# A change to a kernel

A Trainium2 kernel in raw Bass. Each change is traced through the code before it is run; then its result is given, and at the end why.

## The inputs

From the reference program:

~~~python
kernel_name = 'mk_metaformer_d2_conv_nchw256_r4_a414dd'
~~~

The reference program's inputs, by name, type and shape:

~~~text
x: float32 [8, 64, 16, 16]
L0_conv_w_off: float32 [27, 64, 3, 3]
L0_conv_b_off: float32 [27]
L0_conv_w: float32 [64, 64, 3, 3]
L0_conv_b: float32 [64]
L0_conv_gamma: float32 [64]
L0_conv_beta: float32 [64]
L0_conv_run_mean: float32 [64]
L0_conv_run_var: float32 [64]
L0_ffn_U_i: float32 [64, 64]
L0_ffn_V_i: float32 [64, 64]
L0_ffn_b_i: float32 [64]
L0_ffn_U_f: float32 [64, 64]
L0_ffn_V_f: float32 [64, 64]
L0_ffn_b_f: float32 [64]
L0_ffn_U_c: float32 [64, 64]
L0_ffn_V_c: float32 [64, 64]
L0_ffn_b_c: float32 [64]
L0_ffn_U_o: float32 [64, 64]
L0_ffn_V_o: float32 [64, 64]
L0_ffn_b_o: float32 [64]
L1_conv_offset_w: float32 [27, 64, 3, 3]
L1_conv_offset_b: float32 [27]
L1_conv_dcn_w: float32 [64, 64, 3, 3]
L1_ffn_router_w: float32 [8, 64]
L1_ffn_w1: float32 [8, 682, 64]
L1_ffn_w2: float32 [8, 64, 682]
L1_ffn_w3: float32 [8, 682, 64]
~~~

## The kernel

This version passes the check below.

~~~python
from contextlib import ExitStack
import concourse.bass as bass
from concourse import mybir
F32 = mybir.dt.float32
BF16 = mybir.dt.bfloat16
ALU = mybir.AluOpType
ACT = mybir.ActivationFunctionType
AX = mybir.AxisListType
B, C, H, W = 8, 64, 16, 16
T = H * W
BQ = B // 2
COLS = BQ * T
P = 2 * C
TAPS = 9
OFF = 3 * TAPS
PW = W + 2
PADN = PW * PW
NP = 6
KG = 3
MATS = 2 * TAPS * 2
TG = 4
NG = MATS // TG
LAG = 2
RING = 3
SLOTS = 2 * W
E = 8
HID = 682
HT = -(-HID // 128)
HP = HT * 128
NCH = 4
CH = B * T // NCH
JJ = CH // 128
def build(nc, x, consts, conv_w, conv_b, sample_w, bn, lstm_u, lstm_v, lstm_b, router, w13, w2, out):
    with ExitStack() as ctx:
        def sb(name, shape, dt=F32):
            return ctx.enter_context(nc.sbuf_tensor(name, shape, dt))
        def sem(name):
            return ctx.enter_context(nc.semaphore(name))
        bank = [ctx.enter_context(nc.psum_tensor(f"bank{i}", [P, 512], F32)) for i in range(8)]
        tent_c = sb("tent_c", [P, 2, 2, TAPS, 16])
        ident = sb("ident", [P, P])
        mean_w = sb("mean_w", [P, P])
        rank_c = sb("rank_c", [P, E])
        xs = sb("xs", [P, COLS])
        xn = sb("xn", [P, COLS + T])
        xc = sb("xc", [P, COLS])
        sq = sb("sq", [P, COLS])
        pad = [sb(f"pad{p}", [P, PADN]) for p in range(2)]
        convw = [sb(f"convw{l}", [P, 2, NP, OFF]) for l in range(2)]
        convb = sb("convb", [OFF, 2])
        samw = [sb(f"samw{l}", [P, 2, TAPS * C]) for l in range(2)]
        bnp = sb("bnp", [P, 6])
        bnw = sb("bnw", [P, 6])
        om = sb("om", [OFF, T])
        omt = [sb(f"omt{p}", [P, 2, OFF]) for p in range(2)]
        sig = [sb(f"sig{p}", [P, 2, TAPS]) for p in range(2)]
        dist = sb("dist", [P, 2, 2 * TAPS, 16])
        ndist = sb("ndist", [P, 2, 2 * TAPS, 16])
        tent = [sb(f"tent{p}", [P, 2, 2 * TAPS, 16]) for p in range(2)]
        tentx = [sb(f"tentx{p}", [P, 2, TAPS, 16]) for p in range(2)]
        st = [sb(f"st{p}", [P, 2, TAPS, 256]) for p in range(2)]
        smat = sb("smat", [P, RING, TG, 128])
        zw = [sb(f"zw{p}", [P, 2, TAPS * C]) for p in range(2)]
        osb = sb("osb", [P, 2, 2, C])
        ores = sb("ores", [P, T])
        lu = sb("lu", [P, 2, 192])
        lv = sb("lv", [C, 192])
        lb = sb("lb", [1, 192])
        ones = sb("ones", [1, 128])
        hr = sb("hr", [C, SLOTS, B])
        cand = sb("cand", [C, B, 2])
        og = sb("og", [C, B])
        hup = sb("hup", [P, 2, BQ, W])
        rw = sb("rw", [P, 2 * E])
        stage = sb("stage", [P, 2, 2 * HP])
        resid = sb("resid", [P, 2 * HP])
        wa = sb("wa", [P, E, 2 * HP], BF16)
        wb = sb("wb", [P, E, 2 * HP], BF16)
        wc = sb("wc", [P, E, 2 * HP], BF16)
        w2s = sb("w2s", [P, E, HT, C])
        def over(t, at, shape, dt=F32):
            n = 1
            for s in shape[1:]:
                n *= s
            flat = t.rearrange("p a b c -> p (a b c)")
            if dt == BF16:
                return flat[:, at:at + n // 2].bitcast(BF16)
            return flat[:, at:at + n]
        epsc = sb("epsc", [P, 2])
        st0, st1 = st[0][:, :, :, :], st[1][:, :, :, :]
        r12 = over(st0, 0, [P, 2 * COLS], BF16)
        r13 = over(st0, 1024, [P, 2 * COLS], BF16)
        x1 = over(st0, 2048, [P, COLS], BF16)
        x2 = over(st0, 2560, [P, COLS], BF16)
        x3 = over(st0, 3072, [P, COLS], BF16)
        acc = over(st1, 0, [P, 1024]).rearrange("p (j h c) -> p j h c", j=8, h=2)
        silu = over(st1, 1024, [P, 1024]).rearrange("p (u n) -> p u n", u=2)
        hid = over(st1, 2048, [P, 1536]).rearrange("p (u n) -> p u n", u=3)
        gt = over(st1, 3584, [P, 1024]).rearrange("p (k g e) -> p k g e", k=8, e=E)
        spare = smat[:, :, :, :].rearrange("p a b c -> p (a b c)")
        small = spare[:, 0:128].rearrange("p (k g) -> p k g", k=8)
        g1 = spare[:, 128:256].rearrange("p (j h e) -> p j h e", j=8, h=2)
        ge = spare[:, 256:272].rearrange("p (j h) -> p j h", j=8)
        S = {}
        def s(name):
            if name not in S:
                S[name] = sem(name)
            return S[name]
        for l in range(2):
            for n in ("pad_main", "pad_shift", "conv_done", "om_sb", "omt_ps", "omt_sb", "z_ps", "z_act",
                      "z_dve", "sig", "tent", "st_ready", "tr_done", "tr_copied", "sz_done",
                      "dist", "ndist", "tents", "osb", "out_ps", "out_sb", "res"):
                s(f"c{l}_{n}")
        for l in range(4):
            for n in ("mean", "xc", "sq", "var", "sd", "rs", "xn"):
                s(f"n{l}_{n}")
        for n in ("ld_const", "ld_x", "ld_conv", "ld_lstm", "ld_w2", "zero", "bn_a", "bn_d", "g_a", "g_b", "split_up", "tick", "tick_d", "g_c", "m_ge", "m_sm", "stage_in0", "stage_in1",
                  "split", "split_done", "l_x", "l_gi", "l_o", "l_act", "l_oact", "l_c", "l_tc", "l_h", "l_hc",
                  "l_up", "l_res", "l_init", "m_parts", "m_rep", "m_log", "m_max", "m_exp", "m_g", "m_acc0",
                  "m_h", "m_silu", "m_hid", "m_y", "m_acc", "m_tr", "m_out", "st_out"):
            s(n)
        def pixels(t, p0, p1, b4):
            return t[p0:p1, bass.ts(b4, T)]
        block = ctx.enter_context(nc.Block())
        @block.sync
        def _(sp):
            sp.dma_start(xs[0:C, :].rearrange("c (b t) -> c b t", b=BQ), x[0]).then_inc(s("ld_x"), 16)
            sp.dma_start(xs[C:P, :].rearrange("c (b t) -> c b t", b=BQ), x[1]).then_inc(s("ld_x"), 16)
            sp.dma_start(mean_w[:, :], consts[:, 0:P]).then_inc(s("ld_const"), 16)
            sp.dma_start(ident[:, :], consts[:, P:2 * P]).then_inc(s("ld_const"), 16)
            sp.dma_start(rank_c[:, :], consts[:, 2 * P:2 * P + E]).then_inc(s("ld_const"), 16)
            sp.dma_start(tent_c[:, :, :, :, :].rearrange("p a b c d -> p (a b c d)"),
                         consts[:, 2 * P + E:]).then_inc(s("ld_const"), 16)
            def load_expert(e, q):
                for hf in range(2):
                    sp.dma_start(stage[hf * C:hf * C + C, q, :], w13[e]).then_inc(s(f"stage_in{q}"), 16)
            load_expert(0, 0)
            load_expert(1, 1)
            with sp.Fori(1, E // 2) as i:
                for q in range(2):
                    sp.wait_ge(s("split"), 2 * i + q - 1)
                    load_expert(2 * i + q, q)
            for q in range(2):
                sp.wait_ge(s("m_out"), q + 1)
                for hf in range(2):
                    sp.dma_start(out[hf][:, 2 * q:2 * q + 2, :],
                                 xs[hf * C:hf * C + C, q * 512:q * 512 + 512]
                                 .rearrange("c (b t) -> c b t", b=2)).then_inc(s("st_out"), 16)
            sp.wait_ge(s("st_out"), 64)
        @block.tensor
        def _(pe):
            def norm(l, ready):
                for wait_sem, v in ready:
                    pe.wait_ge(s(wait_sem), v)
                for j in range(2):
                    nc.tensor.matmul(bank[j][:, :], mean_w[:, :], xs[:, j * 512:j * 512 + 512],
                                     start=True, stop=True).then_inc(s(f"n{l}_mean"), 1)
                for j in range(2):
                    pe.wait_ge(s(f"n{l}_sq"), j + 1)
                    nc.tensor.matmul(bank[2 + j][:, :], mean_w[:, :], sq[:, j * 512:j * 512 + 512],
                                     start=True, stop=True).then_inc(s(f"n{l}_var"), 1)
            def conv(l):
                c = f"c{l}_"
                pe.sem_inc(s(c + "tr_done"), 1 + NG)
                pe.sem_inc(s(c + "sz_done"), 1)
                pe.sem_inc(s(c + "out_ps"), 1)
                def offsets(m, p):
                    pe.wait_ge(s(c + "pad_main"), 2 * m + 2)
                    pe.wait_ge(s(c + "pad_shift"), m + 1)
                    pe.wait_ge(s(c + "omt_sb"), m)
                    img = pad[p][:, :].rearrange("p (y x) -> p y x", x=PW)
                    for j in range(NP):
                        ky, kx = j // 2, 2 * (j % 2)
                        mm = nc.tensor.matmul(bank[0][0:OFF, 0:T], convw[l][:, p, j, :],
                                              img[:, ky:ky + H, kx:kx + W], start=(j == 0), stop=(j == NP - 1))
                    mm.then_inc(s(c + "conv_done"), 1)
                    def taps(half):
                        pe.wait_ge(s(c + "z_act"), 2 * m + half)
                        pe.wait_ge(s(c + "z_dve"), 2 * m + half)
                        src = sq[:, p * T + half * 128:p * T + half * 128 + 128]
                        for j in range(2):
                            mm = nc.tensor.matmul(bank[1 + j][:, 0:288], src,
                                                  samw[l][:, p, j * 288:j * 288 + 288], start=True, stop=True)
                            mm.then_inc(s(c + "z_ps"), 1)
                    taps(0)
                    pe.wait_ge(s("ld_const"), 64)
                    pe.wait_ge(s(c + "om_sb"), m + 1)
                    for t in range(2):
                        mm = nc.tensor.transpose(bank[0][:, 256 + t * OFF:256 + (t + 1) * OFF],
                                                 om[:, t * 128:t * 128 + 128], ident[0:OFF, 0:OFF])
                    mm.then_inc(s(c + "omt_ps"), 1)
                    taps(1)
                def sample(m, p):
                    for g in range(NG + LAG):
                        if g < NG:
                            last = TG * g + TG - 1
                            pe.wait_ge(s(c + "st_ready"), 1 + 6 * m + last // (2 * KG) + 1)
                            if g >= RING:
                                pe.wait_ge(s(c + "tr_copied"), 1 + NG * m + g - RING + 1)
                            else:
                                pe.wait_ge(s(c + "tr_copied"), 1 + NG * m)
                            for k in range(TG):
                                t, tap, half = (TG * g + k) // 18, (TG * g + k) % 18 // 2, k % 2
                                mm = nc.tensor.transpose(bank[3 + g % RING][:, k * 128:k * 128 + 128],
                                                         st[p][:, t, tap, half * 128:half * 128 + 128], ident[:, :])
                            mm.then_inc(s(c + "tr_done"), 1)
                        if g >= LAG:
                            h = g - LAG
                            pe.wait_ge(s(c + "tr_copied"), 1 + NG * m + h + 1)
                            if h == 0:
                                pe.wait_ge(s(c + "z_act"), 2 * m + 2)
                                pe.wait_ge(s(c + "z_dve"), 2 * m + 2)
                            for k in range(TG):
                                a = TG * h + k
                                t, tap, half = a // 18, a % 18 // 2, k % 2
                                mm = nc.tensor.matmul(bank[6][:, (2 * p + t) * C:(2 * p + t + 1) * C],
                                                      smat[:, h % RING, k, :],
                                                      zw[p][:, half, tap * C:tap * C + C],
                                                      start=(p == 0 and a == 0), stop=(a % 18 == 17),
                                                      skip_group_check=True)
                            mm.then_inc(s(c + "sz_done"), 1)
                def turn(i):
                    pe.wait_ge(s(c + "osb"), i + 1)
                    pe.wait_ge(s(c + "out_sb"), 1 + i)
                    for t in range(2):
                        mm = nc.tensor.transpose(bank[7][:, t * 128:t * 128 + 128],
                                                 osb[:, t, :, :].rearrange("p h c -> p (h c)"), ident[:, :])
                    mm.then_inc(s(c + "out_ps"), 1)
                def pair(i, last):
                    offsets(2 * i + 1, 1)
                    sample(2 * i, 0)
                    if not last:
                        offsets(2 * i + 2, 0)
                    sample(2 * i + 1, 1)
                    turn(i)
                offsets(0, 0)
                with pe.Fori(0, BQ - 1) as i:
                    pair(i, False)
                pair(BQ - 1, True)
            pe.wait_ge(s("ld_const"), 64)
            norm(0, [("ld_x", 32)])
            pe.wait_ge(s("ld_conv"), 16 * 5)
            pe.wait_ge(s("n0_xn"), 2)
            conv(0)
            norm(1, [("c0_res", 1 + BQ)])
            pe.wait_ge(s("ld_lstm"), 16 * 3)
            pe.wait_ge(s("n1_xn"), 2)
            pe.wait_ge(s("l_init"), 4)
            def gates_x(r, q):
                for (bk, lo, m) in ((bank[q], 0, 128), (bank[2 + q], 128, C)):
                    nc.tensor.matmul(bk[0:m, 0:128], lb[:, lo:lo + m], ones[:, :],
                                     start=True, stop=False, skip_group_check=True)
                    for hf in range(2):
                        rhs = xn[:, bass.ds(r * W, COLS)].rearrange("p (b t) -> p b t", b=BQ)[:, :, 0:W]
                        nc.tensor.matmul(bk[0:m, hf * C:hf * C + C], lu[:, hf, lo:lo + m], rhs,
                                         start=False, stop=False, skip_group_check=True)
            gates_x(0, 0)
            with pe.Fori(0, H // 2) as i:
                for q in range(2):
                    for t in range(W):
                        slot = q * W + t
                        pe.wait_ge(s("l_h"), SLOTS * i + slot + 1)
                        prev = hr[:, (slot - 1) % SLOTS, :]
                        gi = bank[q][:, 0:128].rearrange("p (b t) -> p t b", t=W)[:, t, :]
                        go = bank[2 + q][0:C, 0:128].rearrange("p (b t) -> p t b", t=W)[:, t, :]
                        nc.tensor.matmul(gi, lv[:, 0:128], prev, start=False, stop=True,
                                         skip_group_check=True).then_inc(s("l_gi"), 1)
                        nc.tensor.matmul(go, lv[:, 128:192], prev, start=False, stop=True,
                                         skip_group_check=True).then_inc(s("l_o"), 1)
                        if t == 4:
                            gates_x(2 * i + q + 1, 1 - q)
            pe.wait_ge(s("ld_w2"), 48)
            norm(2, [("l_res", H + 2)])
            pe.wait_ge(s("n2_xn"), 2)
            conv(1)
            norm(3, [("c1_res", 1 + BQ)])
            pe.wait_ge(s("n3_xn"), 2)
            for j in range(8):
                mm = nc.tensor.matmul(bank[6][:, j * 16:j * 16 + 16], xn[:, j * 128:j * 128 + 128], rw[:, :],
                                      start=(j == 0), stop=True, skip_group_check=True)
            mm.then_inc(s("m_log"), 1)
            pe.wait_ge(s("m_rep"), 8)
            pe.wait_ge(s("split_done"), 1 + E)
            pe.wait_ge(s("split_up"), E)
            pe.wait_ge(s("ld_w2"), 48)
            U = NCH * HT
            with pe.Fori(0, E) as e:
                for u in range(U + 1):
                    if u < U:
                        ch, t = u // HT, u % HT
                        tok = slice(ch * CH, ch * CH + CH)
                        if u >= 2:
                            pe.wait_ge(s("m_hid"), 1 + U * e + u - 1)
                        else:
                            pe.wait_ge(s("m_hid"), 1 + U * e)
                        for k in range(2):
                            col = k * HP + t * 128
                            bk = bank[2 * k + u % 2]
                            nc.tensor.matmul(bk[:, :], wa[:, e, col:col + 128], r12[:, tok], start=True, stop=False)
                            nc.tensor.matmul(bk[:, :], wb[:, e, col:col + 128], r12[:, tok], start=False, stop=False)
                            mm = nc.tensor.matmul(bk[:, :], wc[:, e, col:col + 128], r13[:, tok],
                                                  start=False, stop=True)
                            mm.then_inc(s("m_h"), 1)
                    if u >= 1:
                        v = u - 1
                        ch, t = v // HT, v % HT
                        pe.wait_ge(s("m_hid"), 1 + U * e + v + 1)
                        if t == 0:
                            if ch >= 2:
                                pe.wait_ge(s("m_acc"), 1 + NCH * e + ch - 1)
                            else:
                                pe.wait_ge(s("m_acc"), 1 + NCH * e)
                        for j in range(JJ):
                            mm = nc.tensor.matmul(bank[4 + ch % 2][:, j * C:j * C + C],
                                                  hid[:, v % 3, j * 128:j * 128 + 128], w2s[:, e, t, :],
                                                  start=(t == 0 and j == 0), stop=(t == HT - 1),
                                                  skip_group_check=True)
                        if t == HT - 1:
                            mm.then_inc(s("m_y"), 1)
            pe.wait_ge(s("m_acc"), 1 + NCH * E)
            for j in range(8):
                mm = nc.tensor.transpose(bank[6 + j // 4][:, j % 4 * 128:j % 4 * 128 + 128],
                                         acc[:, j, :, :].rearrange("p h c -> p (h c)"), ident[:, :])
                if j % 4 == 3:
                    mm.then_inc(s("m_tr"), 1)
        @block.scalar
        def _(act):
            act.dma_start(convw[0][:, :, :, :], conv_w[0]).then_inc(s("ld_conv"), 16)
            act.dma_start(convb[:, :], conv_b).then_inc(s("ld_conv"), 16)
            act.dma_start(samw[0][:, :, :], sample_w[0]).then_inc(s("ld_conv"), 16)
            act.dma_start(bnp[:, :], bn).then_inc(s("ld_conv"), 16)
            act.dma_start(convw[1][:, :, :, :], conv_w[1]).then_inc(s("ld_conv"), 16)
            act.dma_start(samw[1][:, :, :], sample_w[1]).then_inc(s("ld_w2"), 16)
            act.dma_start(lu[:, :, :], lstm_u).then_inc(s("ld_lstm"), 16)
            act.dma_start(lv[:, :], lstm_v).then_inc(s("ld_lstm"), 16)
            act.dma_start(lb[:, :], lstm_b).then_inc(s("ld_lstm"), 16)
            act.dma_start(rw[:, :], router).then_inc(s("ld_w2"), 16)
            act.dma_start(w2s[:, :, :, :], w2).then_inc(s("ld_w2"), 16)
            def norm(l, eps):
                for j in range(2):
                    col = slice(j * 512, j * 512 + 512)
                    act.wait_ge(s(f"n{l}_xc"), j + 1)
                    nc.scalar.activation(sq[:, col], xc[:, col], ACT.Square).then_inc(s(f"n{l}_sq"), 1)
                for j in range(2):
                    col = slice(j * 512, j * 512 + 512)
                    act.wait_ge(s(f"n{l}_var"), j + 1)
                    nc.scalar.activation(sq[:, col], bank[2 + j][:, :], ACT.Sqrt,
                                         bias=epsc[:, eps:eps + 1]).then_inc(s(f"n{l}_sd"), 1)
            def conv(l):
                c = f"c{l}_"
                act.sem_inc(s(c + "tr_copied"), 1)
                act.sem_inc(s(c + "out_sb"), 1)
                def shift(m, p, b4):
                    if not (isinstance(m, int) and m == 0):
                        act.wait_ge(s(c + "z_ps"), 4 * (m - 1))
                    act.wait_ge(s(c + "pad_main"), 2 * m + 1)
                    dst = pad[p][C * (1 - p):C * (1 - p) + C, :].rearrange("c (y x) -> c y x", x=PW)
                    nc.scalar.copy(dst[:, 1:1 + H, 0:W],
                                   pixels(xn, C * p, C * p + C, b4).rearrange("c (y x) -> c y x", x=W))\
                        .then_inc(s(c + "pad_shift"), 1)
                def offsets(m, p, b4_next, more=True):
                    act.wait_ge(s(c + "conv_done"), m + 1)
                    nc.scalar.activation(om[:, :], bank[0][0:OFF, 0:T], ACT.Identity,
                                         bias=convb[:, l:l + 1]).then_inc(s(c + "om_sb"), 1)
                    act.wait_ge(s(c + "z_ps"), 4 * m + 1)
                    nc.scalar.copy(zw[p][:, 0, 0:288], bank[1][:, 0:288]).then_inc(s(c + "z_act"), 1)
                    if not (isinstance(m, int) and m == 0):
                        act.wait_ge(s(c + "tent"), 1 + m - 1)
                    act.wait_ge(s(c + "omt_ps"), m + 1)
                    nc.scalar.copy(omt[p][:, :, :].rearrange("p t k -> p (t k)"), bank[0][:, 256:256 + 2 * OFF])\
                        .then_inc(s(c + "omt_sb"), 1)
                    act.wait_ge(s(c + "z_ps"), 4 * m + 3)
                    nc.scalar.copy(zw[p][:, 1, 0:288], bank[1][:, 0:288]).then_inc(s(c + "z_act"), 1)
                    act.wait_ge(s(c + "omt_sb"), m + 1)
                    nc.scalar.activation(sig[p][:, :, :], omt[p][:, :, 2 * TAPS:OFF], ACT.Sigmoid)\
                        .then_inc(s(c + "sig"), 1)
                    if more:
                        shift(m + 1, 1 - p, b4_next)
                def copies(m, p):
                    for g in range(NG):
                        act.wait_ge(s(c + "tr_done"), 1 + NG * (m + 1) + g + 1)
                        act.wait_ge(s(c + "sz_done"), 1 + NG * m + max(g - RING + 1, 0))
                        nc.scalar.copy(smat[:, g % RING, :, :].rearrange("p k n -> p (k n)"),
                                       bank[3 + g % RING][:, :]).then_inc(s(c + "tr_copied"), 1)
                def result(i):
                    act.wait_ge(s(c + "sz_done"), 1 + NG * (2 * i + 2))
                    act.wait_ge(s(c + "out_ps"), 1 + i)
                    nc.scalar.copy(osb[:, :, :, :].rearrange("p t h c -> p h t c"),
                                   bank[6][:, 0:256].rearrange("p (h t c) -> p h t c", h=2, t=2))\
                        .then_inc(s(c + "osb"), 1)
                    act.wait_ge(s(c + "out_ps"), 1 + i + 1)
                    act.wait_ge(s(c + "res"), 1 + i)
                    if l == 0:
                        nc.scalar.activation(ores[:, :], bank[7][:, 0:T], ACT.Relu, scale=bnw[:, 2:3],
                                             bias=bnw[:, 4:5]).then_inc(s(c + "out_sb"), 1)
                    else:
                        nc.scalar.copy(ores[:, :], bank[7][:, 0:T]).then_inc(s(c + "out_sb"), 1)
                def pair(i, last):
                    offsets(2 * i + 1, 1, i + 1, not last)
                    copies(2 * i, 0)
                    if not last:
                        offsets(2 * i + 2, 0, i + 1)
                    copies(2 * i + 1, 1)
                    result(i)
                act.wait_ge(s(f"n{2 * l}_xn"), 2)
                act.wait_ge(s("zero"), 2)
                shift(0, 0, 0)
                offsets(0, 0, 0)
                with act.Fori(0, BQ - 1) as i:
                    pair(i, False)
                pair(BQ - 1, True)
            act.wait_ge(s("zero"), 4)
            norm(0, 0)
            act.wait_ge(s("ld_conv"), 16 * 5)
            nc.scalar.activation(bnw[:, 0:1], bnp[:, 3:4], ACT.Sqrt, bias=epsc[:, 1:2]).then_inc(s("bn_a"), 1)
            act.wait_ge(s("bn_d"), 5)
            conv(0)
            norm(1, 1)
            act.wait_ge(s("l_init"), 4)
            with act.Fori(0, H // 2) as i:
                for q in range(2):
                    for t in range(W):
                        slot = q * W + t
                        gates = bank[q][:, 0:128].rearrange("p (b t) -> p t b", t=W)[:, t, :]
                        gate_o = bank[2 + q][0:C, 0:128].rearrange("p (b t) -> p t b", t=W)[:, t, :]
                        act.wait_ge(s("l_gi"), SLOTS * i + slot + 1)
                        nc.scalar.activation(cand[:, :, 0], gates[0:C, :], ACT.Tanh).then_inc(s("l_act"), 1)
                        nc.scalar.activation(bank[4][0:C, 0:16].rearrange("p (b k) -> p b k", k=2)[:, :, 1],
                                             gates[C:P, :], ACT.Sigmoid).then_inc(s("l_act"), 1)
                        act.wait_ge(s("l_o"), SLOTS * i + slot + 1)
                        nc.scalar.activation(og[:, :], gate_o, ACT.Sigmoid).then_inc(s("l_oact"), 1)
                        act.wait_ge(s("l_c"), SLOTS * i + slot + 1)
                        nc.scalar.activation(bank[6][0:C, 0:B],
                                             bank[5][0:C, 0:16].rearrange("p (b k) -> p b k", k=2)[:, :, 1],
                                             ACT.Tanh).then_inc(s("l_tc"), 1)
                    act.wait_ge(s("l_h"), SLOTS * i + (q + 1) * W + 1)
                    for hf in range(2):
                        nc.scalar.copy(hup[C * hf:C * hf + C, q, :, :],
                                       hr[:, q * W:q * W + W, BQ * hf:BQ * hf + BQ].rearrange("p t b -> p b t"))\
                            .then_inc(s("l_up"), 1)
            norm(2, 0)
            conv(1)
            norm(3, 1)
            act.wait_ge(s("m_max"), 2)
            nc.scalar.activation(gt[:, 0, :, :], gt[:, 1, :, :], ACT.Exp).then_inc(s("m_exp"), 1)
            U = NCH * HT
            with act.Fori(0, E) as e:
                for u in range(U):
                    act.wait_ge(s("m_h"), 2 * U * e + 2 * u + 1)
                    nc.scalar.activation(silu[:, u % 2, :], bank[u % 2][:, :], ACT.Silu)\
                        .then_inc(s("m_silu"), 1)
        @block.gpsimd
        def _(gp):
            for p in range(2):
                nc.gpsimd.memset(pad[p][:, :], 0.0).then_inc(s("zero"), 1)
            nc.gpsimd.memset(epsc[:, 0:1], 1e-6).then_inc(s("zero"), 1)
            nc.gpsimd.memset(epsc[:, 1:2], 1e-5).then_inc(s("zero"), 1)
            def conv(l):
                c = f"c{l}_"
                def split(e, i, q):
                    gp.wait_ge(s(f"stage_in{q}"), 32 * (i + 1))
                    gp.sem_inc(s("tick"), 1)
                    nc.gpsimd.tensor_copy(wa[:, e, :], stage[:, q, :]).then_inc(s("g_a"), 1)
                    gp.wait_ge(s("g_a"), e + 1)
                    gp.wait_ge(s("split_done"), 1 + e)
                    gp.sem_inc(s("tick"), 1)
                    nc.gpsimd.tensor_tensor(resid[:, :], stage[:, q, :], wa[:, e, :], ALU.subtract)\
                        .then_inc(s("split"), 1)
                    gp.wait_ge(s("split"), e + 1)
                    nc.gpsimd.tensor_copy(wb[:, e, :], resid[:, :]).then_inc(s("g_b"), 1)
                    gp.wait_ge(s("g_b"), e + 1)
                    gp.sem_inc(s("tick"), 1)
                    nc.gpsimd.tensor_tensor(wc[0:C, e, :], resid[0:C, :], wb[0:C, e, :], ALU.subtract)\
                        .then_inc(s("split_done"), 1)
                def add(i):
                    gp.wait_ge(s(c + "out_sb"), 1 + i + 1)
                    gp.sem_inc(s("tick"), 1)
                    nc.gpsimd.tensor_tensor(pixels(xs, 0, P, i), pixels(xs, 0, P, i), ores[:, :], ALU.add)\
                        .then_inc(s(c + "res"), 1)
                def pair(i, last):
                    if l == 0:
                        split(2 * i, i, 0)
                        split(2 * i + 1, i, 1)
                    add(i)
                gp.sem_inc(s(c + "res"), 1)
                with gp.Fori(0, BQ - 1) as i:
                    pair(i, False)
                pair(BQ - 1, True)
            gp.sem_inc(s("split_done"), 1)
            conv(0)
            gp.sem_inc(s("l_res"), 2)
            xsv = xs[:, :].rearrange("p (b t) -> p b t", b=BQ)
            with gp.Fori(0, H // 2) as i:
                for q in range(2):
                    row = bass.ds((2 * i + q) * W, W)
                    gp.wait_ge(s("l_up"), 2 * (2 * i + q + 1))
                    gp.sem_inc(s("tick"), 1)
                    nc.gpsimd.tensor_tensor(xsv[:, :, row], xsv[:, :, row], hup[:, q, :, :], ALU.add)\
                        .then_inc(s("l_res"), 1)
            conv(1)
        @block.vector
        def _(dve):
            def norm(l):
                for j in range(2):
                    col = slice(j * 512, j * 512 + 512)
                    dve.wait_ge(s(f"n{l}_mean"), j + 1)
                    nc.vector.tensor_tensor(xc[:, col], xs[:, col], bank[j][:, :], ALU.subtract)\
                        .then_inc(s(f"n{l}_xc"), 1)
                for j in range(2):
                    col = slice(j * 512, j * 512 + 512)
                    dve.wait_ge(s(f"n{l}_sd"), j + 1)
                    nc.vector.reciprocal(sq[:, col], sq[:, col]).then_inc(s(f"n{l}_rs"), 1)
                    dve.wait_ge(s(f"n{l}_rs"), j + 1)
                    nc.vector.tensor_tensor(xn[:, col], xc[:, col], sq[:, col], ALU.mult)\
                        .then_inc(s(f"n{l}_xn"), 1)
            def conv(l):
                c = f"c{l}_"
                def offsets(m, p):
                    dve.wait_ge(s(c + "z_ps"), 4 * m + 2)
                    nc.vector.tensor_copy(zw[p][:, 0, 288:576], bank[2][:, 0:288]).then_inc(s(c + "z_dve"), 1)
                    dve.wait_ge(s(c + "omt_sb"), m + 1)
                    shift = omt[p][:, :, 0:2 * TAPS].unsqueeze(3).broadcast_to([P, 2, 2 * TAPS, 16])
                    nc.vector.tensor_tensor(dist[:, :, :, :], tent_c[:, :, :, :, :].rearrange("p t a k n -> p t (a k) n"),
                                            shift, ALU.add).then_inc(s(c + "dist"), 1)
                    dve.wait_ge(s(c + "dist"), m + 1)
                    nc.vector.scalar_tensor_tensor(out=ndist[:, :, :, :], in0=dist[:, :, :, :], scalar=-1.0,
                                                   in1=dist[:, :, :, :], op0=ALU.mult, op1=ALU.min)\
                        .then_inc(s(c + "ndist"), 1)
                    dve.wait_ge(s(c + "ndist"), m + 1)
                    if not (isinstance(m, int) and m == 0):
                        dve.wait_ge(s(c + "st_ready"), 1 + 6 * (m - 1))
                    nc.vector.tensor_scalar(tent[p][:, :, :, :], ndist[:, :, :, :], 1.0, 0.0, ALU.add, ALU.max)\
                        .then_inc(s(c + "tents"), 1)
                    dve.wait_ge(s(c + "z_ps"), 4 * m + 4)
                    nc.vector.tensor_copy(zw[p][:, 1, 288:576], bank[2][:, 0:288]).then_inc(s(c + "z_dve"), 1)
                    dve.wait_ge(s(c + "tents"), m + 1)
                    dve.wait_ge(s(c + "sig"), m + 1)
                    nc.vector.tensor_tensor(tentx[p][:, :, :, :], tent[p][:, :, TAPS:2 * TAPS, :],
                                            sig[p][:, :, :].unsqueeze(3).broadcast_to([P, 2, TAPS, 16]), ALU.mult)\
                        .then_inc(s(c + "tent"), 1)
                def image(m, p, b4):
                    if not (isinstance(m, int) and m < 2):
                        dve.wait_ge(s(c + "z_ps"), 4 * (m - 1))
                        dve.sem_inc(s("tick_d"), 1)
                    nc.vector.tensor_copy(
                        pad[p][:, :].rearrange("c (y x) -> c y x", x=PW)[:, 1:1 + H, 1:1 + W],
                        pixels(xn, 0, P, b4).rearrange("c (y x) -> c y x", x=W)).then_inc(s(c + "pad_main"), 1)
                    nc.vector.tensor_copy(sq[:, p * T:p * T + T], pixels(xn, 0, P, b4))\
                        .then_inc(s(c + "pad_main"), 1)
                def outer(m, p):
                    dve.wait_ge(s(c + "tent"), 1 + m + 1)
                    dve.wait_ge(s(c + "tr_done"), 1 + NG * m)
                    for t in range(2):
                        for k in range(0, TAPS, KG):
                            ty = tent[p][:, t, k:k + KG, :].unsqueeze(3).broadcast_to([P, KG, 16, 16])
                            tx = tentx[p][:, t, k:k + KG, :].unsqueeze(2).broadcast_to([P, KG, 16, 16])
                            nc.vector.tensor_tensor(
                                st[p][:, t, k:k + KG, :].rearrange("p k (y x) -> p k y x", x=16), ty, tx, ALU.mult)\
                                .then_inc(s(c + "st_ready"), 1)
                def upper(e):
                    dve.wait_ge(s("g_a"), e + 1)
                    nc.vector.tensor_copy(wc[C:P, e, :], wa[C:P, e, :]).then_inc(s("split_up"), 1)
                def pair(i, last):
                    offsets(2 * i + 1, 1)
                    if not last:
                        image(2 * i + 2, 0, i + 1)
                    outer(2 * i, 0)
                    if l == 0:
                        upper(2 * i)
                    if not last:
                        offsets(2 * i + 2, 0)
                        image(2 * i + 3, 1, i + 1)
                    outer(2 * i + 1, 1)
                    if l == 0:
                        upper(2 * i + 1)
                dve.sem_inc(s(c + "tent"), 1)
                dve.sem_inc(s(c + "st_ready"), 1)
                dve.wait_ge(s(f"n{2 * l}_xn"), 2)
                dve.wait_ge(s("zero"), 2)
                image(0, 0, 0)
                image(1, 1, 0)
                offsets(0, 0)
                with dve.Fori(0, BQ - 1) as i:
                    pair(i, False)
                pair(BQ - 1, True)
            norm(0)
            dve.wait_ge(s("bn_a"), 1)
            nc.vector.reciprocal(bnw[:, 1:2], bnw[:, 0:1]).then_inc(s("bn_d"), 1)
            dve.wait_ge(s("bn_d"), 1)
            nc.vector.tensor_tensor(bnw[:, 2:3], bnw[:, 1:2], bnp[:, 0:1], ALU.mult).then_inc(s("bn_d"), 1)
            nc.vector.tensor_tensor(bnw[:, 3:4], bnp[:, 4:5], bnp[:, 2:3], ALU.subtract).then_inc(s("bn_d"), 1)
            dve.wait_ge(s("bn_d"), 3)
            nc.vector.tensor_tensor(bnw[:, 5:6], bnw[:, 3:4], bnw[:, 2:3], ALU.mult).then_inc(s("bn_d"), 1)
            dve.wait_ge(s("bn_d"), 4)
            nc.vector.tensor_tensor(bnw[:, 4:5], bnw[:, 5:6], bnp[:, 1:2], ALU.add).then_inc(s("bn_d"), 1)
            dve.wait_ge(s("ld_const"), 64)
            conv(0)
            norm(1)
            pairs = lambda b: bank[b][0:C, 0:16]
            dve.wait_ge(s("c0_out_sb"), 1 + BQ)
            nc.vector.memset(hr[:, SLOTS - 1, :], 0.0).then_inc(s("l_init"), 1)
            nc.vector.memset(pairs(4), 0.0).then_inc(s("l_init"), 1)
            nc.vector.memset(pairs(5), 0.0).then_inc(s("l_init"), 1)
            nc.vector.memset(ones[:, :], 1.0).then_inc(s("l_init"), 1)
            nc.vector.memset(xn[:, COLS:COLS + T], 0.0).then_inc(s("l_h"), 1)
            dve.wait_ge(s("l_init"), 4)
            with dve.Fori(0, H // 2) as i:
                for q in range(2):
                    dve.wait_ge(s("l_res"), 1 + 2 * i + q)
                    for t in range(W):
                        slot = q * W + t
                        step = SLOTS * i + slot
                        dve.wait_ge(s("l_h"), step + 1)
                        nc.vector.tensor_tensor(cand[:, :, 1], hr[:, (slot - 1) % SLOTS, :],
                                                pairs(5).rearrange("p (b k) -> p b k", k=2)[:, :, 1],
                                                ALU.mult).then_inc(s("l_hc"), 1)
                        dve.wait_ge(s("l_act"), 2 * step + 2)
                        dve.wait_ge(s("l_hc"), step + 1)
                        nc.vector.tensor_tensor_scan(pairs(5), pairs(4),
                                                     cand[:, :, :].rearrange("p b k -> p (b k)"), 0.0,
                                                     ALU.mult, ALU.add).then_inc(s("l_c"), 1)
                        dve.wait_ge(s("l_oact"), step + 1)
                        dve.wait_ge(s("l_tc"), step + 1)
                        nc.vector.tensor_tensor(hr[:, slot, :], og[:, :], bank[6][0:C, 0:B], ALU.mult)\
                            .then_inc(s("l_h"), 1)
            norm(2)
            conv(1)
            dve.sem_inc(s("m_hid"), 1)
            dve.sem_inc(s("m_acc"), 1)
            norm(3)
            dve.wait_ge(s("n3_xn"), 2)
            nc.vector.tensor_copy(x1, xn[:, 0:COLS]).then_inc(s("m_parts"), 1)
            dve.wait_ge(s("m_parts"), 1)
            nc.vector.tensor_tensor(xc[:, :], xn[:, 0:COLS], x1, ALU.subtract).then_inc(s("m_parts"), 1)
            dve.wait_ge(s("m_parts"), 2)
            nc.vector.tensor_copy(x2, xc[:, :]).then_inc(s("m_parts"), 1)
            dve.wait_ge(s("m_parts"), 3)
            nc.vector.tensor_tensor(x3, xc[:, :], x2, ALU.subtract).then_inc(s("m_parts"), 1)
            dve.wait_ge(s("m_parts"), 4)
            for hf in range(2):
                tok = slice(hf * COLS, hf * COLS + COLS)
                src = slice(hf * C, hf * C + C)
                for dst, lo, part in ((r12, 0, x1), (r12, C, x2), (r13, 0, x1), (r13, C, x3)):
                    nc.vector.tensor_copy(dst[lo:lo + C, tok], part[src, :]).then_inc(s("m_rep"), 1)
            def col(k):
                return gt[:, k, :, :]
            def wide(a):
                return a.unsqueeze(2).broadcast_to([P, 16, E])
            red = [small[:, k, :] for k in range(8)]
            sm = [0]
            def note(ins):
                sm[0] += 1
                ins.then_inc(s("m_sm"), 1)
                dve.wait_ge(s("m_sm"), sm[0])
            rank = rank_c[:, :].unsqueeze(1).broadcast_to([P, 16, E])
            dve.wait_ge(s("m_log"), 1)
            logits = bank[6][:, 0:128].rearrange("p (g e) -> p g e", e=E)
            nc.vector.reduce_max(red[0], logits, AX.X).then_inc(s("m_max"), 1)
            dve.wait_ge(s("m_max"), 1)
            nc.vector.tensor_tensor(col(1), logits, wide(red[0]), ALU.subtract).then_inc(s("m_max"), 1)
            dve.wait_ge(s("m_exp"), 1)
            note(nc.vector.reduce_sum(red[1], col(0), AX.X))
            note(nc.vector.reciprocal(red[2], red[1]))
            note(nc.vector.tensor_tensor(col(2), col(0), wide(red[2]), ALU.mult))
            note(nc.vector.reduce_max(red[3], col(2), AX.X))
            note(nc.vector.tensor_tensor(col(3), col(2), wide(red[3]), ALU.is_equal))
            note(nc.vector.tensor_tensor(col(4), col(3), rank, ALU.mult))
            note(nc.vector.reduce_max(red[4], col(4), AX.X))
            note(nc.vector.tensor_tensor(col(5), col(4), wide(red[4]), ALU.is_equal))
            note(nc.vector.scalar_tensor_tensor(out=col(6), in0=col(5), scalar=-2.0, in1=col(2),
                                                op0=ALU.mult, op1=ALU.add))
            note(nc.vector.reduce_max(red[5], col(6), AX.X))
            note(nc.vector.tensor_tensor(col(3), col(6), wide(red[5]), ALU.is_equal))
            note(nc.vector.tensor_tensor(col(4), col(3), rank, ALU.mult))
            note(nc.vector.reduce_max(red[4], col(4), AX.X))
            note(nc.vector.tensor_tensor(col(7), col(4), wide(red[4]), ALU.is_equal))
            note(nc.vector.scalar_tensor_tensor(out=red[6], in0=red[3], scalar=1e-9, in1=red[5],
                                                op0=ALU.add, op1=ALU.add))
            note(nc.vector.reciprocal(red[7], red[6]))
            note(nc.vector.tensor_tensor(col(5), col(5), wide(red[3]), ALU.mult))
            note(nc.vector.tensor_tensor(col(7), col(7), wide(red[5]), ALU.mult))
            note(nc.vector.tensor_tensor(col(5), col(5), col(7), ALU.add))
            note(nc.vector.tensor_tensor(g1[:, :, :, :].rearrange("p j h e -> p (j h) e"), col(5),
                                         wide(red[7]), ALU.mult))
            note(nc.vector.memset(acc, 0.0))
            U = NCH * HT
            with dve.Fori(0, E) as e:
                dve.wait_ge(s("m_acc"), 1 + NCH * e)
                nc.vector.tensor_copy(ge[:, :, :].unsqueeze(3), g1[:, :, :, bass.ds(e, 1)]).then_inc(s("m_ge"), 1)
                dve.wait_ge(s("m_ge"), e + 1)
                def gather(ch):
                    dve.wait_ge(s("m_y"), NCH * e + ch + 1)
                    dve.wait_ge(s("m_acc"), 1 + NCH * e + ch)
                    for jj in range(JJ):
                        j, hf = ch % 2 * JJ + jj, ch // 2
                        mm = nc.vector.scalar_tensor_tensor(
                            out=acc[:, j, hf, :], in0=bank[4 + ch % 2][:, jj * C:jj * C + C],
                            scalar=ge[:, j, hf:hf + 1], in1=acc[:, j, hf, :], op0=ALU.mult, op1=ALU.add)
                    mm.then_inc(s("m_acc"), 1)
                for u in range(U):
                    dve.wait_ge(s("m_silu"), U * e + u + 1)
                    dve.wait_ge(s("m_h"), 2 * U * e + 2 * u + 2)
                    nc.vector.tensor_tensor(hid[:, u % 3, :], silu[:, u % 2, :], bank[2 + u % 2][:, :],
                                            ALU.mult).then_inc(s("m_hid"), 1)
                    if u % HT == 0 and u > 0:
                        gather(u // HT - 1)
                gather(NCH - 1)
            for q in range(2):
                dve.wait_ge(s("m_tr"), q + 1)
                nc.vector.tensor_tensor(xs[:, q * 512:q * 512 + 512], xs[:, q * 512:q * 512 + 512],
                                        bank[6 + q][:, :], ALU.add).then_inc(s("m_out"), 1)
def kernel(**inputs):
    import numpy as np
    import concourse.bacc as bacc
    from concourse.bass_utils import run_bass_kernel_spmd
    a = {k: np.asarray(v) for k, v in inputs.items()}
    f = np.float32
    q = np.arange(P)
    pos = np.arange(16)
    tap = np.arange(TAPS)
    cy = 8 * np.arange(2)[None, :, None, None] + (q // W)[:, None, None, None] - 1 \
        + (tap // 3)[None, None, :, None] - pos
    cx = 0 * cy + (q % W)[:, None, None, None] - 1 + (tap % 3)[None, None, :, None] - pos
    tents = np.stack([cy, cx], 2).reshape(P, -1)
    mean = np.kron(np.eye(2), np.ones((C, C))) / C
    rank = np.tile(E - np.arange(E), (P, 1))
    consts = np.concatenate([mean, np.eye(P), rank, tents], 1).astype(f)
    def halves(t, fill):
        return np.stack([np.concatenate([t, fill], 0), np.concatenate([fill, t], 0)], 1)
    def conv_weights(w, order):
        w = w[order]
        main = np.stack([w[:, :, ky, kx] for ky in range(3) for kx in (0, 2)], 0)
        zero = np.zeros_like(w[:, :, 0, 0])
        side = np.stack([t for ky in range(3) for t in (w[:, :, ky, 1], zero)], 0)
        return halves(main.transpose(2, 0, 1), side.transpose(2, 0, 1))
    def sample_weights(w):
        t = w.transpose(1, 2, 3, 0).reshape(C, TAPS * C)
        return halves(t, np.zeros_like(t))
    split_yx = list(range(27))
    pairs_yx = list(range(0, 18, 2)) + list(range(1, 18, 2)) + list(range(18, 27))
    conv_w = np.stack([conv_weights(a["L0_conv_w_off"], split_yx), conv_weights(a["L1_conv_offset_w"], pairs_yx)])
    conv_b = np.stack([a["L0_conv_b_off"], a["L1_conv_offset_b"][pairs_yx]], 1)
    sample_w = np.stack([sample_weights(a["L0_conv_w"]), sample_weights(a["L1_conv_dcn_w"])])
    bn = np.stack([a["L0_conv_" + k] for k in ("gamma", "beta", "run_mean", "run_var", "b", "b")], 1)
    bn = np.concatenate([bn, bn], 0)
    gates = ("c", "i", "o")
    u = np.concatenate([a["L0_ffn_U_" + k] for k in gates], 1)
    lstm_u = halves(u, np.zeros_like(u))
    lstm_v = np.concatenate([a["L0_ffn_V_" + k] for k in gates], 1)
    lstm_b = np.concatenate([a["L0_ffn_b_" + k] for k in gates])[None]
    router = np.zeros((P, 2, E), f)
    router[:C, 0], router[C:, 1] = a["L1_ffn_router_w"].T, a["L1_ffn_router_w"].T
    w13 = np.zeros((E, C, 2, HP), f)
    w13[:, :, 0, :HID] = a["L1_ffn_w1"].transpose(0, 2, 1)
    w13[:, :, 1, :HID] = a["L1_ffn_w3"].transpose(0, 2, 1)
    w2 = np.zeros((E, HP, C), f)
    w2[:, :HID] = a["L1_ffn_w2"].transpose(0, 2, 1)
    w2 = w2.reshape(E, HT, 128, C).transpose(2, 0, 1, 3)
    arrays = dict(x=a["x"], consts=consts, conv_w=conv_w, conv_b=conv_b, sample_w=sample_w, bn=bn,
                  lstm_u=lstm_u, lstm_v=lstm_v, lstm_b=lstm_b, router=router.reshape(P, 2 * E),
                  w13=w13.reshape(E, C, 2 * HP), w2=w2)
    arrays = {k: np.ascontiguousarray(v) for k, v in arrays.items()}
    nc = bacc.Bacc("TRN2", target_bir_lowering=False, num_devices=1)
    dram = {k: nc.dram_tensor(k, v.shape, F32, kind="ExternalInput").ap() for k, v in arrays.items()}
    out = nc.dram_tensor("out", (B, C, H, W), F32, kind="ExternalOutput").ap()
    split = lambda t: t.rearrange("(h b) c y x -> h c b (y x)", h=2)
    build(nc, split(dram["x"]), *[dram[k] for k in list(arrays)[1:]], split(out))
    r = run_bass_kernel_spmd(nc, [arrays], core_ids=[0])
    return r.results[0]["out"]
~~~

## The check

Each version is built for the chip and then run in the instruction-level simulator with its race detector on. The run must end, and the outputs must be finite and agree with the reference within bounds. A version can fail by a data race, a semaphore race, a deadlock, NaN or inf, wrong values, a read of memory that it has not written, or a refusal by the build. The simulator fills memory that was never written with NaN and refuses most reads of bytes that still belong to an earlier tile.

## Change 1, to the kernel above

~~~diff
--- before.py
+++ after.py
@@ -68,6 +68,9 @@
         lb = sb("lb", [1, 192])
         ones = sb("ones", [1, 128])
         hr = sb("hr", [C, SLOTS, B])
+        gate_i = sb("gate_i", [C, B, 2])
+        cell = sb("cell", [C, B, 2])
+        tcell = sb("tcell", [C, B])
         cand = sb("cand", [C, B, 2])
         og = sb("og", [C, B])
         hup = sb("hup", [P, 2, BQ, W])
@@ -425,14 +428,12 @@
                         gate_o = bank[2 + q][0:C, 0:128].rearrange("p (b t) -> p t b", t=W)[:, t, :]
                         act.wait_ge(s("l_gi"), SLOTS * i + slot + 1)
                         nc.scalar.activation(cand[:, :, 0], gates[0:C, :], ACT.Tanh).then_inc(s("l_act"), 1)
-                        nc.scalar.activation(bank[4][0:C, 0:16].rearrange("p (b k) -> p b k", k=2)[:, :, 1],
+                        nc.scalar.activation(gate_i[:, :, 1],
                                              gates[C:P, :], ACT.Sigmoid).then_inc(s("l_act"), 1)
                         act.wait_ge(s("l_o"), SLOTS * i + slot + 1)
                         nc.scalar.activation(og[:, :], gate_o, ACT.Sigmoid).then_inc(s("l_oact"), 1)
                         act.wait_ge(s("l_c"), SLOTS * i + slot + 1)
-                        nc.scalar.activation(bank[6][0:C, 0:B],
-                                             bank[5][0:C, 0:16].rearrange("p (b k) -> p b k", k=2)[:, :, 1],
-                                             ACT.Tanh).then_inc(s("l_tc"), 1)
+                        nc.scalar.activation(tcell[:, :], cell[:, :, 1], ACT.Tanh).then_inc(s("l_tc"), 1)
                     act.wait_ge(s("l_h"), SLOTS * i + (q + 1) * W + 1)
                     for hf in range(2):
                         nc.scalar.copy(hup[C * hf:C * hf + C, q, :, :],
@@ -527,8 +528,7 @@
                                                    in1=dist[:, :, :, :], op0=ALU.mult, op1=ALU.min)\
                         .then_inc(s(c + "ndist"), 1)
                     dve.wait_ge(s(c + "ndist"), m + 1)
-                    if not (isinstance(m, int) and m == 0):
-                        dve.wait_ge(s(c + "st_ready"), 1 + 6 * (m - 1))
+                    dve.wait_ge(s(c + "st_ready"), 1 + 6 * m)
                     nc.vector.tensor_scalar(tent[p][:, :, :, :], ndist[:, :, :, :], 1.0, 0.0, ALU.add, ALU.max)\
                         .then_inc(s(c + "tents"), 1)
                     dve.wait_ge(s(c + "z_ps"), 4 * m + 4)
@@ -560,29 +560,24 @@
                 def upper(e):
                     dve.wait_ge(s("g_a"), e + 1)
                     nc.vector.tensor_copy(wc[C:P, e, :], wa[C:P, e, :]).then_inc(s("split_up"), 1)
-                def pair(i, last):
-                    offsets(2 * i + 1, 1)
-                    if not last:
-                        image(2 * i + 2, 0, i + 1)
-                    outer(2 * i, 0)
-                    if l == 0:
-                        upper(2 * i)
-                    if not last:
-                        offsets(2 * i + 2, 0)
-                        image(2 * i + 3, 1, i + 1)
-                    outer(2 * i + 1, 1)
-                    if l == 0:
-                        upper(2 * i + 1)
                 dve.sem_inc(s(c + "tent"), 1)
                 dve.sem_inc(s(c + "st_ready"), 1)
                 dve.wait_ge(s(f"n{2 * l}_xn"), 2)
                 dve.wait_ge(s("zero"), 2)
                 image(0, 0, 0)
                 image(1, 1, 0)
-                offsets(0, 0)
+                def batch(m, p, b4_next):
+                    offsets(m, p)
+                    if b4_next is not None:
+                        image(m + 2, p, b4_next)
+                    outer(m, p)
+                    if l == 0:
+                        upper(m)
                 with dve.Fori(0, BQ - 1) as i:
-                    pair(i, False)
-                pair(BQ - 1, True)
+                    for p in range(2):
+                        batch(2 * i + p, p, i + 1)
+                for p in range(2):
+                    batch(B - 2 + p, p, None)
             norm(0)
             dve.wait_ge(s("bn_a"), 1)
             nc.vector.reciprocal(bnw[:, 1:2], bnw[:, 0:1]).then_inc(s("bn_d"), 1)
@@ -596,11 +591,9 @@
             dve.wait_ge(s("ld_const"), 64)
             conv(0)
             norm(1)
-            pairs = lambda b: bank[b][0:C, 0:16]
-            dve.wait_ge(s("c0_out_sb"), 1 + BQ)
             nc.vector.memset(hr[:, SLOTS - 1, :], 0.0).then_inc(s("l_init"), 1)
-            nc.vector.memset(pairs(4), 0.0).then_inc(s("l_init"), 1)
-            nc.vector.memset(pairs(5), 0.0).then_inc(s("l_init"), 1)
+            nc.vector.memset(gate_i[:, :, :], 0.0).then_inc(s("l_init"), 1)
+            nc.vector.memset(cell[:, :, :], 0.0).then_inc(s("l_init"), 1)
             nc.vector.memset(ones[:, :], 1.0).then_inc(s("l_init"), 1)
             nc.vector.memset(xn[:, COLS:COLS + T], 0.0).then_inc(s("l_h"), 1)
             dve.wait_ge(s("l_init"), 4)
@@ -612,16 +605,16 @@
                         step = SLOTS * i + slot
                         dve.wait_ge(s("l_h"), step + 1)
                         nc.vector.tensor_tensor(cand[:, :, 1], hr[:, (slot - 1) % SLOTS, :],
-                                                pairs(5).rearrange("p (b k) -> p b k", k=2)[:, :, 1],
-                                                ALU.mult).then_inc(s("l_hc"), 1)
+                                                cell[:, :, 1], ALU.mult).then_inc(s("l_hc"), 1)
                         dve.wait_ge(s("l_act"), 2 * step + 2)
                         dve.wait_ge(s("l_hc"), step + 1)
-                        nc.vector.tensor_tensor_scan(pairs(5), pairs(4),
+                        nc.vector.tensor_tensor_scan(cell[:, :, :].rearrange("p b k -> p (b k)"),
+                                                     gate_i[:, :, :].rearrange("p b k -> p (b k)"),
                                                      cand[:, :, :].rearrange("p b k -> p (b k)"), 0.0,
                                                      ALU.mult, ALU.add).then_inc(s("l_c"), 1)
                         dve.wait_ge(s("l_oact"), step + 1)
                         dve.wait_ge(s("l_tc"), step + 1)
-                        nc.vector.tensor_tensor(hr[:, slot, :], og[:, :], bank[6][0:C, 0:B], ALU.mult)\
+                        nc.vector.tensor_tensor(hr[:, slot, :], og[:, :], tcell[:, :], ALU.mult)\
                             .then_inc(s("l_h"), 1)
             norm(2)
             conv(1)
~~~

### Trace

1. Hunks in order.
 - Three new SBUF tensors: `gate_i` and `cell` `[C, B, 2]`, `tcell` `[C, B]`.
 - ScalarE's LSTM writes move from banks 4 and 6 to `gate_i` and `tcell`, and its tanh reads `cell`, not bank 5.
 - In the VectorE `offsets`, the `st_ready` wait becomes `1 + 6 * m` for every m.
 - `pair` becomes `batch`: offsets(m), image(m+2), outer(m), upper(m).
 - The LSTM setup drops `pairs` and the `c0_out_sb` wait, and memsets `gate_i` and `cell`.
 - The VectorE LSTM steps use the new tensors.

2. Space. The total is close, so it is added in bytes per partition.
 - `tent_c` to `rank_c` 3360; `xs`, `xn`, `xc`, `sq` 17408; running 20768.
 - `pad` 2592, `convw` 2592, `convb` 8, `samw` 9216, `bnp` and `bnw` 48, `om` 1024, `omt` 432, `sig` 144: 36824.
 - `dist` and `ndist` 4608, `tent` 4608, `tentx` 2304, `st` 36864: 85208.
 - `smat` 6144, `zw` 9216, `osb` and `ores` 2048, `lu`, `lv`, `lb`, `ones` 3584: 106200.
 - `hr`, `cand`, `og`, `hup`, `rw` 1696, `stage` 12288, `resid` 6144: 126328.
 - `wa`, `wb`, `wc` 73728, `w2s` 12288, `epsc` 8: 212352.

 The new tensors add 64 + 64 + 32 = 160, giving 212512. The Trainium skill's SBUF page gives about 208 KiB usable, or about 212,800. Rounding each tensor to 32 bytes adds 24 + 16 + 48 + 16 + 32 + 32 + 24 = 192, so 212704, with about 100 left. A coarser rounding, to 64 bytes, would bring the old total to 212992, about the limit, and push the new one over. The printed lines do not show the raw allocator's granularity, nor any hidden constants. It fits on the element-alignment rule; a residual risk stays.

3. Does the new `st_ready` wait hang? VectorE adds 1 by `dve.sem_inc`, then 6 per `outer`. offsets(0) waits for 1: met. offsets(1) waits for 7, and outer(0) is now issued earlier. offsets(6) waits for 37 after six outers, 1 + 36. Each is met by earlier work on the same queue, and it also covers the reuse of `tent[p]` and `tentx[p]` against outer(m-2).

4. First trips across engines.
 - VectorE runs image(0), image(1), offsets(0), image(2), outer(0), upper(0), offsets(1), image(3), outer(1), upper(1).
 - TensorE runs offsets(0), offsets(1), sample(0), offsets(2), sample(1), turn(0).

 offsets(0) needs `z_ps` 2 and 4, `omt_sb` 1 and `sig` 1. TensorE's taps(1) needs `z_dve` 1, the first copy of that call. image(2) waits `z_ps` 4, already reached. outer(0) needs `tent` 2 (initial 1 plus batch 0) and `tr_done` 1, while TensorE preloads 10. offsets(1) on VectorE needs `z_ps` 6, and TensorE's offsets(1) needs only `z_dve` 2, `omt_sb` 1, `pad_main` 4 and `pad_shift` 2. Nothing there waits on a later VectorE step.

5. Can a middle trip close a cycle through `upper`? VectorE's upper(2) waits `g_a` 3. GpSimd reaches split(2) after add(0), which needs `out_sb` 2, so result(0), so turn(0) and sample(1). sample(1) needs outer(1), issued before. TensorE's offsets(2), ahead of sample(1), needs `z_dve` 4 and 5, and the 5 is offsets(2)'s first copy, ahead of upper(2). ScalarE's offsets(2) ends in shift(3), which waits `pad_main` 7: image(3)'s first copy, issued before outer(1). Then copies(1) and result(0) run. No cycle. outer(2) waits `tr_done` 19 = 10 + 9, which is sample(0).

6. Last trips. `Fori(0, BQ - 1)` covers m = 0..5, with images 2..7; the tail is batches 6 and 7 with none. upper(6) waits `g_a` 7, from split(6), after add(2), after turn(2), which TensorE issues before offsets(7). outer(7) needs `tr_done` 64 = 10 + 54, sample(5), also ahead. The image index i + 1 for m + 2 agrees with the old calls.

7. Does image(m+2), now earlier, overwrite live data? It writes `pad[p]` and `sq[:, p*T...]`, last read by TensorE's convolution and taps of batch m. It waits `z_ps` `4 * (m + 1)`, the last of batch m's taps. The Trainium skill's tensor engine page has matmuls completing in program order, so the convolution has finished as well. ScalarE's shift(m) wrote the same `pad[p]` before that convolution, which waited on `pad_shift`. The next shift waits `pad_main` `2 * (m + 2) + 1`. Ordered.

8. `zw[p]` half: offsets(m) waits `z_ps` `4 * m + 2`, issued on TensorE after sample(m-2), the last reader. `dist` is rewritten only after the `ndist` wait of the previous batch, and `ndist` after its `tents` wait. `omt[p]` and `sig[p]`, written by ScalarE, wait `tent` >= m, meaning batches up to m-2 have finished. Closed.

9. LSTM initial bytes. `gate_i` and `cell` are memset whole, and `l_init` still totals 4 (`hr`, `gate_i`, `cell`, `ones`). ScalarE waits `l_init` 4 before its first `gate_i[:, :, 1]` write, and VectorE waits for it too. `gate_i[:, :, 0]` stays zero, so the scan restarts at each pair and then computes i times candidate plus `cand[:, :, 1]`, as before. `tcell` is written before its read by `l_tc`.

10. The removed `c0_out_sb` wait guarded banks 4 and 5. The memsets now hit SBUF bytes with no earlier user, while `hr`, `ones` and the tail of `xn` have no convolution writer. No other line uses `pairs`.

11. LSTM reuse. ScalarE rewrites `gate_i` at step k + 1 after `l_gi`, whose matmul waited `l_h` for step k, and VectorE issued that after the scan and after `l_tc`; ScalarE itself also waited `l_c`. `cell` is read by the multiply (`l_hc` waited before the scan) and by tanh (`l_tc` waited before `l_h`). `tcell` is read by the `hr` product, whose `l_h` gates the next step. At slot 31 to 0 the same counts continue through `SLOTS * i`.

12. Legality. The scan's two SBUF inputs start at partition 0, as do `cand`/`cell`, `hr`/`cell` and `og`/`tcell`, so the quadrant warning on the vector engine page does not apply. All are fp32. The sigmoid reads PSUM from partition 64 and writes SBUF from 0; `hup` already has ScalarE crossing halves. `[:, :, 1]` is a plain stride of 2. Banks 4, 5 and 6 lose users only.

13. Weighing. No unordered access, cycle or unwritten read turned up. The riskiest new access is image(m+2) ahead of outer(m), closed by `dve.wait_ge(s(c + "z_ps"), 4 * (m - 1))`. The remaining doubt is the hundred or so spare bytes of SBUF, which would show as a build refusal. The forecast is a pass.

Verdict before the run: it passes the check (chance of passing: 88 in 100).

### Result

The version passed the check.

## Why change 1 passed

A near version deadlocked:

~~~text
DeadlockException: Deadlock detected!
simulate(): machine quiescent with 6 timeline(s) still parked — deadlock:
  The program has branches, so an instruction said to be still to come may never run.
  Core 0: PE is stuck at I-1559 (EventSemaphore, just after kernel.py:282): split_up (Sem182) is 0 and must be >= 8. Nothing found on this core adds to it.
  Core 0: PL is stuck at I-4442 (EventSemaphore, just after kernel.py:479): barrier_Pool_Activation_PE_DVE_SP_gather (Sem96) is 0 and must be >= 4. SP I-4439 (Drain, just after kernel.py:149) would add 1, but comes 5 instructions after I-90, where SP is stuck; 3 more instructions would add to it.
[cut]
~~~

From that version to this one:

~~~diff
--- before.py
+++ after.py
@@ -567,12 +567,16 @@
                 image(0, 0, 0)
                 image(1, 1, 0)
+                def batch(m, p, b4_next):
+                    offsets(m, p)
+                    if b4_next is not None:
+                        image(m + 2, p, b4_next)
+                    outer(m, p)
+                    if l == 0:
+                        upper(m)
+                with dve.Fori(0, BQ - 1) as i:
+                    for p in range(2):
+                        batch(2 * i + p, p, i + 1)
                 for p in range(2):
-                    offsets(p, p)
-                    outer(p, p)
-                with dve.Fori(1, BQ) as i:
-                    for p in range(2):
-                        image(2 * i + p, p, i)
-                        offsets(2 * i + p, p)
-                        outer(2 * i + p, p)
+                    batch(B - 2 + p, p, None)
             norm(0)
             dve.wait_ge(s("bn_a"), 1)
~~~

The rule comes from the code. Before the expert matmuls TensorE runs `pe.wait_ge(s("split_up"), E)`, with `E = 8`. The only line that adds to that semaphore is the copy in `upper(e)`, `.then_inc(s("split_up"), 1)`, which also fills `wc[C:P, e, :]`.

The change removes `pair`, which held both `upper` calls, so the count could most easily have been lost there. `batch` restores it with `if l == 0:` and `upper(m)`. The `Fori` covers m = 0 to 5 and the tail m = 6 and 7, so there are eight increments.

The near version's loops call `image`, `offsets` and `outer` but never `upper`. Its message says "split_up (Sem182) is 0 and must be >= 8. Nothing found on this core adds to it." The differing hunk adds that call; it also issues each `image` from batch 2 on earlier, which adds nothing to `split_up`. The Pool line in the message waits at a barrier for SP and others, so it is likely a consequence.

The waits inside `upper` close no cycle. `upper(2)` waits `g_a` 3, and `split(2)` follows `add(0)`, whose inputs need VectorE only as far as `offsets(2)`'s first copy, which is queued before `upper(2)`.

On a chip. No chip run of this version is shown, and a pass in the simulator leaves that open.

The trace in hindsight. The forecast was right. Steps 5 and 6 decided it in part: they close the waits that `upper` adds. No step counts `split_up` to 8, the risk the near version shows.

Step 4 is false in "needs only `z_dve` 2": TensorE's `offsets(1)` also waits `z_act` 2 before its first taps, then `om_sb` 2, `z_act` 3 and `z_dve` 3. These are met, so its conclusion stands.

Step 13 is false in "riskiest new access is image(m+2) ahead of outer(m)": the old `pair` already put `image(2 * i + 2, ...)` before `outer(2 * i, 0)`. What is new for the images is each `image(m + 2, ...)` ahead of `offsets(m + 1, ...)`, such as `image(2 * i + 2, ...)` ahead of `offsets(2 * i + 1, 1)`.

Step 2 left the allocator's rounding open; the pass settles that the tensors fit.

To carry over. When per-batch work is regrouped into a new helper, count every semaphore increment of the removed helper against the constant its consumer waits for, here `split_up` against `E`, besides checking the order of the waits.
